# A change to a kernel

A Trainium2 kernel in Tile. Each change is traced through the code before it is run; then its result is given, and at the end why.

## The inputs

The reference program's inputs, by name, type and shape:

~~~text
x: float32 [16, 256, 256]
ctx_1024: float32 [16, 120, 256]
g_xattn: float32 [1]
g_ffn: float32 [1]
L0_xattn_pe: float32 [512, 64]
L0_xattn_W_in: float32 [256, 256]
L0_xattn_b_in: float32 [256]
L0_xattn_g_ln: float32 [256]
L0_xattn_beta_ln: float32 [256]
L0_xattn_Wp1: float32 [64, 320]
L0_xattn_bp1: float32 [320]
L0_xattn_Wp2: float32 [320, 256]
L0_xattn_bp2: float32 [256]
L0_xattn_a: float32 [1]
L0_xattn_g1: float32 [256]
L0_xattn_be1: float32 [256]
L0_xattn_W1a: float32 [256, 512]
L0_xattn_b1a: float32 [512]
L0_xattn_W1b: float32 [512, 256]
L0_xattn_b1b: float32 [256]
L0_xattn_g2: float32 [256]
L0_xattn_be2: float32 [256]
L0_xattn_W2a: float32 [256, 512]
L0_xattn_b2a: float32 [512]
L0_xattn_W2b: float32 [512, 256]
L0_xattn_b2b: float32 [256]
L0_ffn_Wm: float32 [256, 256]
L0_ffn_bm: float32 [256]
L0_ffn_expert_emb: float32 [32, 16]
L0_ffn_W1: float32 [16, 32, 128]
L0_ffn_b1: float32 [16, 128]
L0_ffn_W2: float32 [16, 128, 32]
L0_ffn_b2: float32 [16, 32]
L0_ffn_Wo: float32 [256, 256]
L0_ffn_bo: float32 [256]
~~~

## The kernel

This version passes the check below. Parts that the changes do not touch are left out, as marked.

~~~python
from contextlib import ExitStack
from functools import partial
from itertools import chain
import concourse.bass as bass
import concourse.tile as tile
from concourse import mybir
from concourse.masks import make_identity
from concourse._compat import with_exitstack
FP = mybir.dt.float32
FR = mybir.dt.float32r
I32 = mybir.dt.int32
AF = mybir.ActivationFunctionType
ALU = mybir.AluOpType
AX = mybir.AxisListType
PSUM = bass.MemoryType.PSUM
DRAM = bass.MemoryType.DRAM
P = 128
B, L, D = 16, 256, 256
S = 120
SH = S // 2
SQ = SH // 2
LF = 512
DPOS = 64
DP1 = DPOS + D
DFF = 2 * D
NM = DFF // P
H, HD, E, I = 8, 32, 16, 128
NT = B * L // P
NB = 8
TB = 512
EPS = 1e-5
PW = 320
CH = 8
NK = P // CH
KST = 3 * HD + 2
GE = 2
AHEAD = 2
COPIES = 4
LOG2E = 1.4426950408889634
MAGIC = 1.5 * 2**23 + 127
EXP2 = (-0.00132646, 0.00967162, -0.05550735, 0.2402224, -0.69314698)
NH = 3
WIN = L + SQ
N1 = 4
FINISH = 8 * 3 * D
ROUTE = 12 * TB + 6 * TB
MLP = 24 * TB + 12 * NM * D
IDLE = 2 * TB
PARTS = 1, 1, 1
HALVES = ("turn", "first", "turn", "first"), ("conv", "second", "conv", "second")
PREPARE = 20
LAG = 2
LOAD = E + 2
LASTS = 20, 20
SWITCH = 16, 16
COLS, at = {}, 0
# ... lines 57 to 62 left out
NCOL = at
ROWS_Z = {n: i * D for i, n in enumerate(("b_in", "g_ln", "beta_ln"))}
ROWS = {n: i * D for i, n in enumerate(("b1b", "b2b", "bo"))}
NROW = 3 * D
# ... lines 67 to 70 left out
):
    nc = tc.nc
    dram = ctx.enter_context(tc.tile_pool(name="dram", bufs=1, space=DRAM))
    base = ctx.enter_context(tc.tile_pool(name="base", bufs=1))
    const = ctx.enter_context(tc.tile_pool(name="const", bufs=1))
    small = ctx.enter_context(tc.tile_pool(name="small", bufs=2))
    x_tiles = x.rearrange("(t p) d -> p t d", p=P)
    out_tiles = out.rearrange("(t p) d -> p t d", p=P)
    cv = const.tile([P, NCOL], FP, name="cv")
    ident = const.tile([P, P], FP, name="ident")
    rev = const.tile([P, E], FP, name="rev")
    Y = const.tile([P, NT, D], FP, name="Y")
    mv1 = const.tile([P, NT, 2], FP, name="mv1")
    mv2 = const.tile([P, NT, 2], FP, name="mv2")
    mv3 = const.tile([P, NT, 2], FP, name="mv3")
    def col(name, i=0, n=P):
        c = COLS[name] + i
        return cv[0:n, c : c + 1]
    def scalar(name, func):
        t = const.tile([P, 1], FP, name=f"s_{name}")
        nc.scalar.activation(t, col(name), func)
        return t
    def split(hi, lo, src, scale, eng=None):
        eng = eng or nc.vector
        eng.tensor_scalar(hi, src, scale, None, ALU.mult)
        nc.vector.scalar_tensor_tensor(lo, src, scale, hi.bitcast(FP), ALU.mult, ALU.subtract)
    def rsqrt_eps(*args, **kwargs):
        gen = rsqrt_some(*args, **kwargs)
        try:
            while True:
                next(gen)
        except StopIteration as e:
            return e.value
    def rsqrt_some(name, v, n, parts=P, twice=False, pool=small, bufs=2):
        m = 2 * n if twice else n
        ve, r, t = (
            pool.tile([P, m], FP, name=f"{name}_{k}", tag=f"{name}_{k}", bufs=bufs)[0:parts]
            for k in ("ve", "r", "t")
        )
        nc.vector.tensor_scalar(ve[:, 0:n], v, EPS, None, ALU.add)
        if twice:
            nc.vector.tensor_scalar(ve[:, n:], v, 1 + EPS, EPS * EPS, ALU.mult, ALU.add)
        nc.vector.tensor_scalar(
            t.bitcast(I32), ve.bitcast(I32), 1, None, ALU.arith_shift_right
        )
        nc.vector.tensor_scalar(
            r.bitcast(I32), t.bitcast(I32), -1.0, float(0x5F3759DF), ALU.mult, ALU.add
        )
        for _ in range(3):
            yield
            nc.vector.scalar_tensor_tensor(t, r, -0.5, r, ALU.mult, ALU.mult)
            nc.vector.tensor_tensor(t, t, ve, ALU.mult)
            nc.vector.scalar_tensor_tensor(r, t, 1.5, r, ALU.add, ALU.mult)
        return r
    def stats(mv, i, src, parts=P):
        st = small.tile([P, 6], FP, name="bn", tag="bn", bufs=4)[0:parts]
        nc.vector.bn_stats(st, src)
        nc.vector.bn_aggr(mv[0:parts, i, :], st)
    def offset(mean, r, n):
        off = small.tile([P, n], FP, name="off", tag=f"off{n}", bufs=4)
        nc.vector.scalar_tensor_tensor(off, mean, -1.0, r, ALU.mult, ALU.mult)
        return off
    def normed(dst, src, mv, t0, r, off=None):
        mean = mv[:, t0 : t0 + 4, 0]
        for j in range(4):
            c = slice(j, j + 1)
            if off is not None:
                nc.scalar.activation(
                    dst[:, j, :], src[:, j, :], AF.Identity, bias=off[:, c], scale=r[:, c]
                )
            else:
                nc.vector.tensor_scalar(
                    dst[:, j, :], src[:, j, :], mean[:, c], r[:, c], ALU.subtract, ALU.mult
                )
    def parted(dst, src, row, n):
        for j in range(0, 4, 4 // n):
            k = slice(j, j + 4 // n)
            nc.gpsimd.tensor_tensor(
                dst[:, k, :], src[:, k, :], row.unsqueeze(1).to_broadcast([P, 4 // n, D]), ALU.add
            )
    def three(out, pairs):
        n = len(pairs)
        for i, ((l_hi, l_lo), (r_hi, r_lo)) in enumerate(pairs):
            for j, (l, r) in enumerate(((l_hi, r_hi), (l_hi, r_lo), (l_lo, r_hi))):
                nc.tensor.matmul(
                    out=out, lhsT=l, rhs=r, start=(i == 0 and j == 0),
                    stop=(i == n - 1 and j == 2),
                )
    def shift_through(ps, w, be, b, dst):
        for m in range(NM):
            for k in range(2):
                nc.tensor.matmul(
                    out=ps[:, m : m + 1], lhsT=w[:, k, bass.ts(m, P)], rhs=col(be, k),
                    start=(k == 0), stop=(k == 1),
                )
            yield
        c = COLS[b]
        nc.vector.tensor_tensor(dst, ps[:, 0:NM], cv[:, c : c + NM], ALU.add)
    def pair(pool, name, shape, bufs=1):
        return tuple(
            pool.tile(shape, FR, name=f"{name}_{k}", tag=f"{name}_{k}", bufs=bufs)
            for k in ("hi", "lo")
        )
    def turn(job, bank, place=None):
        job.nt = place or pair(base, "nt", [P, 2, TB])
        for k in range(2):
            ps = bank("turn")
            for j in range(4):
                nc.tensor.transpose(ps[:, bass.ts(j, P)], job.n[:, j, bass.ts(k, P)], ident)
            hi, lo = (t[:, k] for t in job.nt)
            nc.scalar.copy(hi, ps)
            nc.vector.tensor_tensor(lo, ps, hi.bitcast(FP), ALU.subtract)
            yield 4 * P
    def project(ps, job, w, m):
        hi, lo = job.nt
        c = bass.ts(m, P)
        three(ps, [((w[0][:, k, c], w[1][:, k, c]), (hi[:, k], lo[:, k])) for k in range(2)])
    behind = {}
    def first(job, bank, w, b, bh, by_table):
        job.s = []
        for m in range(NM):
            ps = bank("first")
            project(ps, job, w, m)
            if job.room:
                hi, lo, f = job.room(m)
            else:
                hi, lo = pair(s_in[0], "s", [P, TB], s_in[1])
                f = base.tile([P, TB], FP, name="silu", tag="silu", bufs=2)
            job.s.append((hi, lo))
            if by_table:
                nc.scalar.activation(hi, ps, AF.Silu, bias=b[:, m : m + 1])
                behind["act"] = nc.scalar.activation(f, ps, AF.Silu, bias=b[:, m : m + 1])
            else:
                nc.scalar.activation(f, ps, AF.Tanh, bias=bh[:, m : m + 1], scale=0.5)
                nc.vector.tensor_scalar(f, f, 0.5, 0.5, ALU.mult, ALU.add)
                nc.vector.scalar_tensor_tensor(f, ps, b[:, m : m + 1], f, ALU.add, ALU.mult)
                nc.vector.tensor_copy(hi, f)
            eng = nc.vector if by_table and m >= NM // 2 else nc.gpsimd
            ins = eng.tensor_tensor(lo, f, hi.bitcast(FP), ALU.subtract)
            if eng is nc.gpsimd:
                behind["pool"] = ins
            yield 6 * TB
    def second(job, bank, v, done, wide, bias=None):
        s = job.s
        def part(ps, j2, j, k, halves, whole):
            c = bass.ts(2 * j2 + j, P)
            for i, (l, r) in halves:
                nc.tensor.matmul(
                    out=ps[:, j, :], lhsT=s[k][l][:, c], rhs=v[r][:, k],
                    start=(k == 0 and i == 0 and not (whole and (j or bias))),
                    stop=(k == NM - 1 and i == 2 and not (whole and not j)),
                )
        halves = tuple(enumerate(((0, 0), (0, 1), (1, 0))))
        def two():
            return bank("second").rearrange("p (j d) -> p j d", j=2)
        if wide:
            both = [two(), two()]
            if bias:
                for ps in both:
                    nc.tensor.matmul(
                        out=ps, lhsT=bias[0], rhs=bias[1].unsqueeze(1).to_broadcast([2 * HD, 2, D]),
                        start=True, stop=False,
                    )
            for k in range(NM):
                for h in (halves[:2], halves[2:]):
                    for j in range(4):
                        part(both[j // 2], j // 2, j % 2, k, h, True)
                if k < NM - 1:
                    yield
            for j2 in range(2):
                done(j2, both[j2])
            yield
            return
        for j2 in range(2):
            ps = two()
            for j in range(2):
                for k in range(NM):
                    part(ps, j2, j, k, halves, False)
                if j == 0:
                    yield 3 * NM * D
            done(j2, ps)
            yield 3 * NM * D
    class Mlp2:
        def __init__(self, i, room=None):
            self.i, self.room = i, room
        def norms(self):
            t0 = 4 * self.i
            for j in range(4):
                stats(mv2, t0 + j, Y[:, t0 + j, :])
            self.r = rsqrt_eps("r2", mv2[:, t0 : t0 + 4, 1], 4)
        def load(self):
            t0 = 4 * self.i
            self.x = base.tile([P, 4, D], FP, name="xr", tag="xr")
            nc.sync.dma_start(self.x, x_tiles[:, t0 : t0 + 4, :])
        def prep(self):
            t0 = 4 * self.i
            self.n = base.tile([P, 4, D], FP, name="n", tag="n")
            normed(self.n, Y[:, t0 : t0 + 4, :], mv2, t0, self.r)
        def stream(self):
            t0 = 4 * self.i
            nc.vector.scalar_tensor_tensor(
                self.x, Y[:, t0 : t0 + 4, :], tgx, self.x, ALU.mult, ALU.add
            )
            parted(self.x, self.x, tb2b, PARTS[0])
        def first(self, bank):
            return first(self, bank, w2, b2f, b2h, self.i < 2)
        def second(self, bank):
            t0 = 4 * self.i
            def done(j2, ps):
                y = Y[:, t0 + 2 * j2 : t0 + 2 * j2 + 2, :]
                nc.vector.scalar_tensor_tensor(
                    y, ps, tgx, self.x[:, 2 * j2 : 2 * j2 + 2, :], ALU.mult, ALU.add
                )
                for j in (t0 + 2 * j2, t0 + 2 * j2 + 1):
                    stats(mv3, j, Y[:, j, :])
            return second(self, bank, v2, done, self.i < 2)
# ... lines 287 to 301 left out
    NG = 4 * H
    grp = [P, NG, E]
    g_d = {}
    class Route:
        def __init__(self, i):
            self.i = i
        def norms(self):
            t0 = 4 * self.i
            self.r = rsqrt_eps("r3", mv3[:, t0 : t0 + 4, 1], 4)
        def prep(self):
            t0 = 4 * self.i
            y = Y[:, t0 : t0 + 4, :]
            self.n = base.tile([P, 4, D], FP, name="n", tag="n")
            normed(self.n, y, mv3, t0, self.r)
        def shift(self):
            y = Y[:, 4 * self.i : 4 * self.i + 4, :]
            parted(y, y, tbo, PARTS[2])
        def first(self, bank):
            self.t = pair(route, "t", [P, 2, TB])
            self.td = dram.tile([2, 2, P, TB], FP, name="t_d", tag="t_d", bufs=2)
            for q in range(2):
                hi, lo = (t[:, q] for t in self.t)
                ps = bank("first")
                project(ps, self, wm, q)
                nc.scalar.activation(hi, ps, AF.Identity, bias=col("bm", q))
                nc.vector.scalar_tensor_tensor(
                    lo, ps, col("bm", q), hi.bitcast(FP), ALU.add, ALU.subtract
                )
                for k, t in enumerate((hi, lo)):
                    nc.sync.dma_start(self.td[q, k], t.bitcast(FP))
                yield 6 * TB
        def second(self, bank):
            ps = bank("second")
            pairs = [((bd[0][:, q], bd[1][:, q]), tuple(t[:, q] for t in self.t)) for q in range(2)]
            three(ps, pairs)
            yield from self.choose(ps)
        def choose(self, ps):
            lg = route.tile([P, TB], FP, name="gt", tag="gt")
            nc.vector.transpose(lg, ps)
            lg = lg.rearrange("p (g e) -> p g e", e=E)
            def t3(name):
                return route.tile(grp, FP, name=name, tag=name)
            def t2(name):
                return small.tile([P, NG], FP, name=name, tag=name, bufs=1)
            def wide(t):
                return t.unsqueeze(2).to_broadcast(grp)
# ... lines 348 to 354 left out
            if self.i:
                yield from exp(d, ex, c, one)
            else:
                nc.scalar.activation(ex, d, AF.Exp)
            yield
# ... lines 360 to 384 left out
            gt = route.tile([P, TB], FP, name="gt", tag="gt")
            nc.vector.transpose(gt, self.ex.rearrange("p g e -> p (g e)"))
            yield
            gd = dram.tile([H, COPIES, E, TB], FP, name="g_d", tag="g_d", bufs=2)
            for k in range(COPIES):
                nc.sync.dma_start(gd[:, k], gt)
            g_d[self.i] = gd
    def some(gen, n=1):
        for _ in range(n):
            next(gen, None)
    def fetch_gates(n, t):
        per = 2 * E // GE
        i, q, e = n // per, n % per // (E // GE), n % (E // GE) * GE
        src = bass.AP(
            tensor=g_d[i].tensor, offset=g_d[i].offset + (4 * q * COPIES * E + e) * TB,
            ap=[[E * TB, 4 * COPIES], [0, HD // COPIES], [1, GE * TB]],
        )
        nc.sync.dma_start(t.rearrange("p e t -> p (e t)"), src)
    def load_stacks(i, td):
        for q in range(2):
            t = stacks[(2 * i + q) % 3]
            for part, k in enumerate((0, 1, 0)):
                nc.sync.dma_start(
                    t[bass.ts(part, HD)].bitcast(FP), td[q, k].rearrange("(h r) t -> r h t", r=HD)
                )
    with ExitStack() as ph:
        banks = {
            name: ph.enter_context(tc.tile_pool(name=f"b_{name}", bufs=2, space=PSUM))
            for name in ("turn", "first", "second", "conv")
        }
        def bank(name):
            return banks[name].tile([P, TB], FP, name=f"b_{name}", tag=f"b_{name}")
        early = ph.enter_context(tc.tile_pool(name="early", bufs=2, side="right"))
        s_in = early, NM + 2
        cst = ph.enter_context(ExitStack())
        conv_p = cst.enter_context(tc.tile_pool(name="conv_p", bufs=1, side="right"))
        front_st = ph.enter_context(ExitStack())
        front = front_st.enter_context(tc.tile_pool(name="front", bufs=1))
        zn = conv_p.tile([P, P // 2, 2, 3 * B], FP, name="zn")
        w1 = tuple(early.tile([P, 2, DFF], FR, name=f"w1_{k}", bufs=1) for k in ("hi", "lo"))
        v1 = tuple(early.tile([P, NM, D], FR, name=f"v1_{k}", bufs=1) for k in ("hi", "lo"))
        filt_d = dram.tile([D, 2 * PW], FP, name="filt_d")
        xs, hankel = {}, {}
        bc = front.tile([P, NROW], FP, name="bc", bufs=1)
        def row(name):
            return bc[:, ROWS[name] : ROWS[name] + D]
        def load_x(i):
            xs[i] = early.tile([P, 4, D], FP, name="xb", tag="xb", bufs=3)
            queue = nc.gpsimd if 2 <= i <= N1 else nc.sync
            queue.dma_start(xs[i], x_tiles[:, 4 * i : 4 * i + 4, :])
        def hank_tile():
            return conv_p.tile([P, CH * WIN], FP, name="hk", tag="hk", bufs=NH)
        def load_hankel(n):
            t = hank_tile().rearrange("p (c w) -> p c w", c=CH)
            for g in range(2):
                for par in range(2):
                    src = bass.AP(
                        tensor=filt_d.tensor,
                        offset=filt_d.offset + (g * P + n * CH) * 2 * PW + par * PW,
                        ap=[[1, SQ], [2 * PW, CH], [1, WIN]],
                    )
                    o = g * P // 2 + par * SQ
                    nc.sync.dma_start(t[o : o + SQ], src)
            hankel[n] = t
        def staged(src, k, n, queue):
            t = early.tile([P, 4 * D], FP, name="stage", tag="stage", bufs=2)
            t = t.rearrange("p (k n) -> p k n", n=n)[:, 0:k]
            queue.dma_start(t, src)
            return t
# ... lines 454 to 458 left out
        wp2 = f2[:, LF + DP1 : LF + DP1 + 3 * D].rearrange("p (m d) -> p m d", m=3)
        nc.sync.dma_start(cv, cols)
        nc.sync.dma_start(pe_sb, pe_t)
        nc.sync.dma_start(wp1, Wp1)
        nc.sync.dma_start(wp2[:, 0:2, :], Wp2[0 : 2 * P, :].rearrange("(c p) n -> p c n", p=P))
        nc.sync.dma_start(wp2[0:DPOS, 2, :], Wp2[2 * P : DP1, :])
        w_in = front.tile([P, 2, D], FP, name="w_in")
        nc.scalar.dma_start(w_in, W_in.rearrange("(c p) n -> p c n", p=P))
# ... lines 467 to 473 left out
        def load_ctx(g):
            nc.scalar.dma_start(ctx_sb[g], ctx_r[:, :, bass.ts(g, 4 * P)])
        load_ctx(0)
        b_in = front.tile([P, D], FP, name="b_in")
        nc.gpsimd.memset(b_in, 0.0)
        nc.scalar.dma_start(b_in[0:1], rows_z[0:D].unsqueeze(0))
        gz = front.tile([P, 2, P], FP, name="gz")
# ... lines 481 to 501 left out
        ones = front.tile([P, 8 * TB // P], FR, name="ones")
        nc.gpsimd.memset(ones.bitcast(FP), 1.0)
        nc.scalar.copy(ones, ones.bitcast(FP))
        unit = dram.tile([P, 8 * TB // P], FP, name="unit")
        nc.scalar.dma_start(unit, ones.bitcast(FP))
        pick = early.tile([2 * HD, P], FR, name="pick", bufs=1)
# ... lines 508 to 512 left out
        def two_parts(t, src):
            nc.vector.tensor_copy(t, src[0 : 2 * HD])
            nc.vector.tensor_tensor(t[low], src[low], t[low].bitcast(FP), ALU.subtract)
        one_row = front.tile([P, P // 2], FP, name="one_row")
        nc.gpsimd.memset(one_row, 0.0)
        nc.gpsimd.memset(one_row[0:1], 1.0)
        both = front.tile([P, P], FP, name="both")
# ... lines 520 to 525 left out
        for w in (w_in[:, 0], w_in[:, 1], b_in[0:1]):
            n = w.shape[0]
            mean = front.tile([P, 1], FP, name="w_mean", tag="w_mean", bufs=3)[0:n]
# ... lines 529 to 531 left out
        b1_in = early.tile([2 * HD, D], FR, name="b1_in", bufs=1)
        two_parts(b1_in, row("b1b"))
        nc.gpsimd.memset(zn[:, :, :, B : 2 * B], 0.0)
        filt = front.tile([P, 2, 2, PW], FP, name="filt")
# ... lines 536 to 539 left out
        nea = const.tile([P, 1], FP, name="nea")
# ... lines 541 to 568 left out
        class Context:
            def __init__(self, half):
                self.half = half
            def product(self):
                self.ss = front.tile([P, 16], FP, name="ss", tag="ss", bufs=2)
                for t in range(4):
# ... lines 575 to 591 left out
                    sq = front.tile([P, 4, P], FP, name="sq", tag="sq")
# ... lines 593 to 598 left out
            def norm(self):
                var = bank("turn")[:, 0:16]
                nc.tensor.matmul(out=var, lhsT=both, rhs=self.ss, start=True, stop=True)
                rz = rsqrt_eps("rz", var, 16, pool=front)
                for j in range(16):
                    b, k = 8 * self.half + j // 2, j % 2
                    nc.vector.scalar_tensor_tensor(
                        zn[:, :, k, b : b + 2 * B + 1 : 2 * B],
                        z_sb[:, 4 * self.half + j // 4, j % 4].rearrange("p (r e) -> p r e", e=2),
                        rz[:, j : j + 1], gz[:, 1].rearrange("p (r e) -> p r e", e=2),
                        ALU.mult, ALU.add,
                    )
# ... lines 611 to 613 left out
        def roots(first, last):
            for _ in some_roots(first, last):
                pass
        def some_roots(first, last):
            n, t = 4 * (last - first), slice(4 * first, 4 * last)
            r = yield from rsqrt_some(f"r1{first}", mv1[:, t, 1], n, twice=True, pool=early, bufs=1)
            both = [(r[:, k : k + n], offset(mv1[:, t, 0], r[:, k : k + n], n)) for k in (n, 0)]
            for i in range(first, last):
                c = bass.ts(i - first, 4)
                root[i] = [(r[:, c], off[:, c]) for r, off in both]
        def early_roots():
            for first, last in ((2, N1), (N1, NB)):
                for i in range(first, last):
                    t = conv_p.tile([P, 4, D], FP, name="xt", tag="xt", bufs=2)
                    nc.gpsimd.dma_start(t, x_tiles[:, 4 * i : 4 * i + 4, :])
                    for j in range(4):
                        stats(mv1, 4 * i + j, t[:, j, :])
                        if j % 2:
                            yield
                yield from some_roots(first, last)
                yield
        class Mlp1:
            room = None
            def __init__(self, i):
                self.i = i
            def norms(self):
                i = self.i
                if i + 1 < NB and i + 1 not in xs:
                    load_x(i + 1)
                self.x = xb = xs.pop(i)
                if i < 2:
                    for j in range(4):
                        stats(mv1, 4 * i + j, xb[:, j, :])
                    roots(i, i + 1)
            def prep(self):
                i, t0, xb = self.i, 4 * self.i, self.x
                (r_n, off_n), (r_x, off_x) = root[i]
                self.n = early.tile([P, 4, D], FP, name="n1", tag="n1")
                normed(self.n, xb, mv1, t0, r_n, off_n if i > N1 else None)
                normed(xb, xb, mv1, t0, r_x, off_x)
            def first(self, bank):
                return first(self, bank, w1, b1f, None, True)
            def second(self, bank):
                def done(j2, ps):
                    nonlocal done_b
                    xb = self.x[:, 2 * j2 : 2 * j2 + 2, :]
                    t = 4 * self.i + 2 * j2
                    y = Y[:, t : t + 2, :]
                    d = done_k * CH
                    def part(t, c):
                        return t.rearrange("p j (g d) -> p j g d", g=2)[:, :, :, c]
                    was, to_be = slice(0, d), slice(d, P)
                    if d:
                        x_c, y_c = part(xb, was), part(y, was)
                        nc.vector.tensor_tensor(x_c, part(ps, was), x_c, ALU.add)
                        nc.gpsimd.tensor_tensor(y_c, x_c, y_c, ALU.mult)
                    if d < P:
                        nc.vector.tensor_tensor(
                            part(y, to_be), part(ps, to_be), part(xb, to_be), ALU.add
                        )
                    done_b += 1
                return second(self, bank, v1, done, True, (pick, b1_in))
        y4 = Y.rearrange("p (b h) (g d) -> p h b g d", h=2, g=2)
        turned = {}
        def conv_mm(n):
            hk = hankel.pop(n)
            outs = [bank("conv") for g in range(2)]
            t = conv_p.tile([P, 2, L], FP, name="cvs", tag="cvs", bufs=2)
# ... lines 682 to 715 left out
        def conv():
            for k in range(NK):
                conv_mm(k)
                if k:
                    conv_turn(k - 1)
                yield
            conv_turn(NK - 1)
            yield
        b1f, b2f, b2h = (const.tile([P, NM], FP, name=n) for n in ("b1f", "b2f", "b2h"))
        def folded(t, g, be, b, w, f):
            for _ in shift_through(bank("first"), t, be, b, f):
                yield
            for k in range(2):
                split(w[0][:, k], w[1][:, k], t[:, k], col(g, k))
# ... lines 730 to 737 left out
        for _ in turn(m0, bank):
# ... lines 739 to 742 left out
        for _ in m0.first(bank):
            pass
        tb2b = const.tile([P, D], FP, name="tb2b")
        nc.vector.tensor_scalar(tb2b, row("b2b"), tgx, None, ALU.mult)
        tbo = const.tile([P, D], FP, name="tbo")
        nc.vector.tensor_scalar(tbo, row("bo"), tgf, None, ALU.mult)
        front_st.close()
        late = ctx.enter_context(tc.tile_pool(name="late", bufs=1))
        w2 = pair(late, "w2", [P, 2, DFF])
        v2 = pair(late, "v2", [P, NM, D])
        def halves(parts, src):
            with tc.issue_after(behind["act"].ins):
                nc.scalar.copy(parts[0], src)
            with tc.issue_after(behind["pool"].ins):
                nc.gpsimd.tensor_tensor(parts[1], src, parts[0].bitcast(FP), ALU.subtract)
        def early_weights():
            t = staged(W2a.rearrange("(c p) n -> p c n", p=P), 2, DFF, nc.gpsimd)
            yield from folded(t, "g2", "be2", "b2a", w2, b2f)
            nc.vector.tensor_scalar(b2h, b2f, 0.5, None, ALU.mult)
            yield
            t = staged(W2b.rearrange("(c p) n -> p c n", p=P), NM, D, nc.gpsimd)
            halves(v2, t)
            yield
        def units(t):
            nc.sync.dma_start(
                t[3 * HD : KST].rearrange("p h t -> p (h t)").bitcast(FP),
                unit.rearrange("(r p) c -> r (p c)", r=2),
            )
        def late_weights():
            def parts(dst, src):
                nc.scalar.copy(dst[0], src)
                nc.gpsimd.tensor_tensor(dst[1], src, dst[0].bitcast(FP), ALU.subtract)
            t_wm = staged(Wm.rearrange("(c p) n -> p c n", p=P), 2, D, nc.sync)
            t = early.tile([P, 4 * D], FP, name="stage", tag="stage", bufs=2)
            t = t.rearrange("p (q c) -> p q c", c=P)[:, 0:2]
            nc.gpsimd.memset(t, 0.0)
            for q in range(2):
                for g in range(4):
                    nc.sync.dma_start(t[bass.ts(g, HD), q, bass.ts(4 * q + g, E)], emb)
            yield
            parts(wm, t_wm)
            parts(bd, t)
            yield
            ts = []
            for q in range(2):
                ee = slice(8 * q, 8 * q + 8)
                t = early.tile([P, 4 * D], FP, name="stage", tag="stage", bufs=2)
                t = t.rearrange("p (e i) -> p e i", i=I)[0:KST]
                for g in range(3):
                    nc.sync.dma_start(t[bass.ts(g, HD)], W1[ee].rearrange("e h i -> h e i"))
                for k in range(2):
                    nc.sync.dma_start(
                        t[3 * HD + k : 3 * HD + k + 1], b1[ee].unsqueeze(0)
                    )
                ts.append((wst[0:KST, ee], t))
            nc.sync.dma_start(w2s, W2.rearrange("e i o -> i e o"))
            yield
            low, top = slice(2 * HD, KST), slice(3 * HD, 3 * HD + 1)
            for w, t in ts:
                nc.scalar.copy(w, t)
                nc.gpsimd.tensor_tensor(w[low], t[low], w[low].bitcast(FP), ALU.subtract)
            for w, t in ts:
                nc.scalar.copy(w[top], t[top])
            yield
            t = staged(Wo.rearrange("(c p) n -> p c n", p=P), 2, D, nc.sync)
            yield
            parts(wo, t)
            yield
        jobs = [m0] + [Mlp1(i) for i in range(1, NB)]
        side, weights, since = conv(), chain(early_roots(), early_weights()), 0
        def mixed(gen, n=9):
            nonlocal since
            for _ in range(n):
                if next(gen, gen) is gen:
                    break
                since += 1
                if since % 2 == 0:
                    some(side)
                some(weights)
        def mlps1(first, last):
            for n in range(first, last):
                job, nxt, soon = (jobs[k] if k < NB else None for k in (n, n + 1, n + 2))
                if soon:
                    soon.norms()
                rest = job.second(bank)
                mixed(rest, 1)
                if nxt:
                    mixed(turn(nxt, bank))
                ahead = nxt.first(bank) if nxt else iter(())
                for gen in (rest, ahead, rest, ahead):
                    mixed(gen, 1)
                mixed(rest)
                if soon and n < last - 1:
                    soon.prep()
                mixed(ahead)
        jobs[1].norms()
        jobs[1].prep()
        mlps1(0, N1)
        some(side, NK + 1)
        cst.close()
        late2 = ctx.enter_context(tc.tile_pool(name="late2", bufs=1))
        route = ctx.enter_context(tc.tile_pool(name="route", bufs=1))
        wm = pair(late2, "wm", [P, 2, D])
        bd = pair(late2, "bd", [P, 2, P])
        wst = late2.tile([P, E, I], FR, name="wst")
        wo = pair(late2, "wo", [P, 2, D])
        w2s = late2.tile([I, E, HD], FP, name="w2s")
        stacks = [late2.tile([P, 4, TB], FR, name=f"stack{k}") for k in range(3)]
        ctx.enter_context(tc.manual_schedule())
        def last_bank(_):
            return bank("conv")
        def room(m):
            f = route.tile([P, TB], FP, name="silu0", tag=("c", "d")[m % 2])
            return stacks[0][:, m], stacks[1][:, m], f
        place = tuple(stacks[2][:, 2 * k : 2 * k + 2] for k in range(2))
        def whole(*gens):
            for gen in gens:
                for _ in gen:
                    pass
        mlp20, mlp21, route0 = Mlp2(0, room), Mlp2(1), Route(0)
        weights = late_weights()
        some(weights)
        mlp20.load()
        mlp20.norms()
        mlp20.prep()
        jobs[5].prep()
        some(weights)
        whole(jobs[4].second(bank))
        whole(turn(mlp20, last_bank, place))
        whole(turn(jobs[5], bank))
        mlp20.stream()
        some(weights)
        whole(mlp20.first(last_bank))
        some(weights)
        whole(mlp20.second(last_bank))
        for t in stacks[:2]:
            units(t)
        route0.norms()
        route0.prep()
        whole(jobs[5].first(bank))
        jobs[6].norms()
        jobs[6].prep()
        whole(turn(route0, last_bank, place))
        route0.shift()
        rest = jobs[5].second(bank)
        some(rest, 2)
        whole(route0.first(last_bank))
        whole(rest)
        some(weights)
        def behind_it():
            yield from turn(jobs[6], bank)
            yield from jobs[6].first(bank)
            jobs[7].norms()
            jobs[7].prep()
            yield from jobs[6].second(bank)
            yield from turn(jobs[7], bank)
            yield from jobs[7].first(bank)
            mlp21.load()
            mlp21.norms()
            mlp21.prep()
            yield from jobs[7].second(bank)
            yield from turn(mlp21, bank)
            mlp21.stream()
            yield from mlp21.first(bank)
            yield from mlp21.second(bank)
        rest = behind_it()
        for n, _ in enumerate(route0.second(last_bank)):
            if n == 0:
                load_stacks(0, route0.td)
            some(rest)
        first_gates = [stacks[2][:, 2 * k : 2 * k + 2].bitcast(FP) for k in range(2)]
        for n, t in enumerate(first_gates):
            fetch_gates(n, t)
        whole(rest)
        whole(weights)
    with ExitStack() as ph:
        hps_p, eo_p, aux_p = (
            ph.enter_context(tc.tile_pool(name=name, bufs=2, space=PSUM))
            for name in ("hps", "eo", "aux")
        )
        exps = ph.enter_context(tc.tile_pool(name="exps", bufs=1, side="right"))
        combs, gates, due, now = {}, {}, {}, 0
        def later(d, f, *args):
            due.setdefault(now + d, []).append(partial(f, *args))
        def spawn(d, gen):
            def go():
                if next(gen, gen) is not gen:
                    later(1, go)
            later(d, go)
        def bank():
            return aux_p.tile([P, TB], FP, name="aux", tag="aux")
        def load_gates(n):
            t = exps.tile([P, GE, TB], FP, name="gates", tag="gates", bufs=AHEAD + 1)
            fetch_gates(n, t)
            gates[n] = t
        def hidden(i, q, e, g2):
            st = stacks[(2 * i + q) % 3]
            ps = hps_p.tile([I, 2, TB], FP, name="hps", tag="hps")
            for g in range(2):
                nc.tensor.matmul(
                    out=ps[:, g, :], lhsT=wst[0:KST, e, :], rhs=st[0:KST, 2 * g2 + g, :],
                    start=True, stop=True,
                )
            t = exps.tile([I, 2, TB], FP, name="hid", tag="hid", bufs=6)
            nc.scalar.activation(t, ps, AF.Gelu)
            return t
        def combine(n, i, q, e, hid):
# ... lines 950 to 952 left out
            eo = eo_p.tile([P, TB], FP, name="eo", tag="eo")
            for g in range(4):
                nc.tensor.matmul(
                    out=eo[bass.ts(g, HD)], lhsT=w2s[:, e, :], rhs=hid[g // 2][:, g % 2, :],
                    start=True, stop=True,
                )
            if e == 0:
                combs[i, q] = exps.tile([P, TB], FP, name="comb", tag="comb", bufs=2)
            comb = combs[i, q]
            to = comb if e == 0 else exps.tile([P, TB], FP, name="part", tag="part", bufs=2)
# ... lines 963 to 965 left out
            if e == E - 1:
                later(2, parts_of, i, q, comb)
        def parts_of(i, q, comb):
            high, low = combs[i, q] = pair(exps, "split", [P, TB], 2)
            nc.vector.tensor_copy(high, comb)
            eng = nc.gpsimd if i + 1 < NB else nc.vector
            eng.tensor_tensor(low, comb, high.bitcast(FP), ALU.subtract)
        def finish(i):
            for j2 in range(2):
                ps = bank().rearrange("p (j d) -> p j d", j=2)
                for j in range(2):
                    c = bass.ts(2 * j2 + j, P)
                    three(ps[:, j, :], [
                        (tuple(t[:, c] for t in combs[i, q]), (wo[0][:, q], wo[1][:, q]))
                        for q in range(2)
                    ])
                    if j:
                        later(1, finished, i, j2, ps)
                    yield
        def finished(i, j2, ps):
            t0 = 4 * i + 2 * j2
            yy = Y[:, t0 : t0 + 2, :]
            nc.vector.scalar_tensor_tensor(yy, ps, tgf, yy, ALU.mult, ALU.add)
            later(1, nc.sync.dma_start, out_tiles[:, t0 : t0 + 2, :], yy)
        def half(ps, job, w, m, k):
            hi, lo = job.nt
            c = bass.ts(m, P)
            for j, (l, r) in enumerate(((0, hi), (1, hi), (0, lo))):
                nc.tensor.matmul(
                    out=ps, lhsT=w[l][:, k, c], rhs=r[:, k],
                    start=(k == 0 and j == 0), stop=(k == 1 and j == 2),
                )
        def heads(job):
            job.t = pair(route, "t", [P, 2, TB])
            job.td = dram.tile([2, 2, P, TB], FP, name="t_d", tag="t_d", bufs=2)
            for q in range(2):
                ps = bank()
                for k in range(2):
                    half(ps, job, wm, q, k)
                    if k:
                        later(1, headed, job, q, ps)
                    yield
        def headed(job, q, ps):
            hi, lo = (t[:, q] for t in job.t)
            nc.scalar.activation(hi, ps, AF.Identity, bias=col("bm", q))
            nc.vector.scalar_tensor_tensor(
                lo, ps, col("bm", q), hi.bitcast(FP), ALU.add, ALU.subtract
            )
            for k, t in enumerate((hi, lo)):
                later(1 + k, nc.sync.dma_start, job.td[q, k], t.bitcast(FP))
        def logits(job):
            ps = bank()
            for q in range(2):
                rs = tuple(t[:, q] for t in job.t)
                for j, (l, r) in enumerate(((0, 0), (0, 1), (1, 0))):
                    nc.tensor.matmul(
                        out=ps, lhsT=bd[l][:, q], rhs=rs[r], start=(q == 0 and j == 0),
                        stop=(q == 1 and j == 2),
                    )
                if q:
                    spawn(1, job.choose(ps))
                yield
        def layer(job):
            job.s = []
            for m in range(NM):
                ps = bank()
                for k in range(2):
                    half(ps, job, w2, m, k)
                    if k:
                        later(1, silu, job, m, ps)
                    yield
        def silu(job, m, ps):
            f, u = (base.tile([P, TB], FP, name=n, tag="silu", bufs=2) for n in ("silu", "u"))
            nc.scalar.activation(f, ps, AF.Tanh, bias=b2h[:, m : m + 1], scale=0.5)
            nc.scalar.activation(u, ps, AF.Identity, bias=b2h[:, m : m + 1], scale=0.5)
            hi, lo = pair(exps, "s", [P, TB], NM)
            job.s.append((hi, lo))
            nc.vector.scalar_tensor_tensor(f, f, 1.0, u, ALU.add, ALU.mult)
            nc.vector.tensor_copy(hi, f)
            nc.gpsimd.tensor_tensor(lo, f, hi.bitcast(FP), ALU.subtract)
        def layer2(job):
            for j2 in range(2):
                ps = bank().rearrange("p (j d) -> p j d", j=2)
                for j in range(2):
                    c = bass.ts(2 * j2 + j, P)
                    for k in range(NM):
                        for i, (l, r) in enumerate(((0, 0), (0, 1), (1, 0))):
                            nc.tensor.matmul(
                                out=ps[:, j, :], lhsT=job.s[k][l][:, c], rhs=v2[r][:, k],
                                start=(k == 0 and i == 0), stop=(k == NM - 1 and i == 2),
                            )
                        if k == NM - 1 and j:
                            later(1, gated, job, j2, ps)
                        if k % 2:
                            yield
        def gated(job, j2, ps):
            t0 = 4 * job.i + 2 * j2
            nc.vector.scalar_tensor_tensor(
                Y[:, t0 : t0 + 2, :], ps, tgx, job.x[:, 2 * j2 : 2 * j2 + 2, :], ALU.mult, ALU.add
            )
            for j in range(2):
                later(1, stats, mv3, t0 + j, Y[:, t0 + j, :])
        def norm_some(job, mv, j):
            t0 = 4 * job.i + j
            for k in range(2):
                nc.vector.tensor_scalar(
                    job.n[:, j + k, :], Y[:, t0 + k, :], mv[:, t0 + k, 0:1],
                    job.r[:, j + k : j + k + 1], ALU.subtract, ALU.mult,
                )
        def lay_some(job, j):
            if not j:
                t = exps.tile([P, 4, D], FP, name="laid", tag="laid")
                job.lay = t.rearrange("p j d -> p (j d)")
            v = job.lay.rearrange("p (b j t) -> p b j t", j=4, t=HD)
            for k in range(j, j + 2):
                nc.vector.transpose(v[:, :, k, :], job.n[:, k, :])
            if j:
                later(1, lay_down, job)
        def lay_down(job):
            job.laid = dram.tile([2 * P, TB], FP, name="laid_d", tag="laid_d", bufs=4)
            for a in range(4):
                nc.sync.dma_start(
                    job.laid.rearrange("(b i) (a c) -> a i b c", i=HD, a=4)[a],
                    job.lay[bass.ts(a, HD)].rearrange("p (b c) -> p b c", c=P),
                )
        def normal(job, mv):
            job.n = base.tile([P, 4, D], FP, name="n", tag="n")
            norm_some(job, mv, 0)
            yield
            norm_some(job, mv, 2)
            lay_some(job, 0)
            yield
            lay_some(job, 2)
        def fetch(job):
            t = base.tile([P, 4, D], FP, name="n", tag="n")
            job.turned = t.rearrange("p j d -> p (j d)").rearrange("p (k c) -> p k c", k=2)
            nc.sync.dma_start(job.turned, job.laid.rearrange("(k f) c -> f k c", k=2))
        def split_laid(job):
            job.nt = pair(base, "nt", [P, 2, TB])
            for k in range(2):
                hi, lo = (t[:, k].rearrange("p (j a t) -> p j a t", j=4, t=HD) for t in job.nt)
                src = job.turned[:, k].rearrange("p (a j t) -> p j a t", j=4, t=HD)
                nc.vector.tensor_copy(hi, src)
                nc.gpsimd.tensor_tensor(lo, src, hi.bitcast(FP), ALU.subtract)
                yield
        def stream(job):
            t0 = 4 * job.i
            job.x = base.tile([P, 4, D], FP, name="xr", tag="xr")
            nc.sync.dma_start(job.x, x_tiles[:, t0 : t0 + 4, :])
            for _ in range(3):
                yield
            for j in range(0, 4, 2):
                v = job.x[:, j : j + 2, :]
                nc.vector.scalar_tensor_tensor(
                    v, Y[:, t0 + j : t0 + j + 2, :], tgx, v, ALU.mult, ALU.add
                )
                yield
                nc.gpsimd.tensor_tensor(
                    v, v, tb2b.unsqueeze(1).to_broadcast([P, 2, D]), ALU.add
                )
        def shifted(job):
            for j in range(4):
                t = 4 * job.i + j
                nc.gpsimd.tensor_tensor(Y[:, t, :], Y[:, t, :], tbo, ALU.add)
                yield
        def early_stats():
            for t in range(12, NT):
                stats(mv2, t, Y[:, t, :])
                if t % 2:
                    yield
            r = yield from rsqrt_some("r2", mv2[:, 12:NT, 1], NT - 12)
            for i in range(3, NB):
                mlps[i].r = r[:, 4 * i - 12 : 4 * i - 8]
        routes = {i: Route(i) for i in range(1, NB)}
        mlps = {i: Mlp2(i) for i in range(2, NB)}
        def begun(i):
            a, m, m3 = routes.get(i + 1), mlps.get(i + 2), mlps.get(i + 3)
            if i == 0:
                at = {"split": 0, "heads": range(2, 6), "logits": (7, 8)}
                yield (3,), partial(fetch, m)
                yield (6,), partial(spawn, 0, split_laid(m))
                yield (9,), partial(spawn, 0, stream(m))
                yield (1,), partial(spawn, 0, early_stats())
                yield range(9, 17), layer(m)
                yield range(18, 26), layer2(m)
            else:
                at = {"split": 5, "heads": range(7, 11), "logits": (11, 12)}
                if a:
                    yield (2,), partial(fetch, a)
                    yield (15,), partial(spawn, 0, shifted(a))
                if m:
                    yield range(0, 4), layers.pop(i + 2)
                    yield (8,), partial(spawn, 0, stream(m))
                    yield range(18, 26), layer2(m)
                yield (4, 5, 13, 14), finish(i - 1)
            if a:
                yield (at["split"],), partial(spawn, 0, split_laid(a))
                yield at["heads"], heads(a)
                yield at["logits"], logits(a)
                if i == 0:
                    yield (E - LAG + 1,), lambda: units(stacks[2])
                yield (E - LAG + 1,), lambda: load_stacks(i + 1, a.td)
            if m:
                yield (28,), lambda: spawn(0, rooted(routes[i + 2]))
            if m3:
                yield (8 + 8 * (not i),), partial(spawn, 0, normal(m3, mv2))
                yield (22,), partial(fetch, m3)
                yield (25,), partial(spawn, 0, split_laid(m3))
                layers[i + 3] = layer(m3)
                yield range(28, 32), layers[i + 3]
        layers = {}
        def rooted(job):
            job.norms()
            yield
            yield from normal(job, mv3)
        def before():
            nonlocal now
            a, m = routes[1], mlps[2]
            for j in range(4):
                stats(mv2, 8 + j, Y[:, 8 + j, :])
            m.r = rsqrt_eps("r2", mv2[:, 8:12, 1], 4)
            a.norms()
            for job, mv in ((a, mv3), (m, mv2)):
                whole(normal(job, mv))
                now += 1
                run_due()
                later(1, fetch, job) if job is a else None
            whole(shifted(a))
            now += 1
            run_due()
        def run_due():
            for f in due.pop(now, ()):
                f()
        now = -9
        gates.update(enumerate(first_gates))
        per = 2 * E
        steps = [(i, q, e) for i in range(NB) for q in range(2) for e in range(E)]
        hids = {n: [hidden(*steps[n], g2) for g2 in range(2)] for n in range(LAG)}
        before()
        for n, step in enumerate(steps):
            now = n
            i, s = n // per, n % per
            if s == 0:
                at_step = {}
                for when, what in begun(i):
# ... lines 1211 to 1218 left out
            if n % GE == GE - 1 and n // GE + AHEAD < len(steps) // GE:
                load_gates(n // GE + AHEAD)
            run_due()
            for what in at_step.get(s, ()):
                if callable(what):
                    what()
                else:
                    next(what)
            run_due()
        for _ in range(2):
            now += 1
            run_due()
        whole(finish(NB - 1))
        for _ in range(3):
            now += 1
            run_due()
def kernel(**inputs):
    import numpy as np
    import concourse.bacc as bacc
    from concourse.bass_utils import run_bass_kernel_spmd
    given = {k: np.asarray(v) for k, v in inputs.items()}
    xa = {k[len("L0_xattn_") :]: v for k, v in given.items() if k.startswith("L0_xattn_")}
    ff = {k[len("L0_ffn_") :]: v for k, v in given.items() if k.startswith("L0_ffn_")}
    cols = np.zeros((P, NCOL), np.float32)
    def put(name, v):
        v = v.reshape(-1, v.shape[-1]) if v.ndim > 1 else v.reshape(-1, min(P, v.shape[0]))
        cols[: v.shape[1], COLS[name] : COLS[name] + v.shape[0]] = v.T
    put("bp1", xa["bp1"][: 2 * P])
# ... lines 1247 to 1250 left out
    put("b2", np.tile(ff["b2"], (1, P // HD)))
# ... lines 1252 to 1277 left out
    for name, a in args.items():
        a = np.ascontiguousarray(a)
        arrays[f"in_{name}"] = a
        aps.append(
            nc.dram_tensor(
# ... lines 1283 to 1285 left out
    aps.append(nc.dram_tensor("out_0", (B * L, D), FP, kind="ExternalOutput").ap())
# ... lines 1287 to 1291 left out
~~~

## The check

Each version is built for the chip and then run in the instruction-level simulator with its race detector on. The run must end, and the outputs must be finite and agree with the reference within bounds. A version can fail by a data race, a semaphore race, a deadlock, NaN or inf, wrong values, a read of memory that it has not written, or a refusal by the build. The simulator fills memory that was never written with NaN and refuses most reads of bytes that still belong to an earlier tile. Tile gives a tile its slot at its first write; tiles of one tag take their slots in the order in which the code first writes them, while other ready work may be reordered; a deadlock over slots is found when the kernel is built. The race detector takes semaphore waits and drains, with what follows from them, as order. Queue order serves between TensorE's matmuls and transposes, except in the row-tile case below; on another engine it does not order a compute instruction's write after an earlier compute instruction's read, whatever the distance. It also counts as data races, when nothing orders them, two engines on one PSUM bank and 32-partition quadrant, reads included; two matmuls from different row tiles of one tiling mode into one bank and quadrant; and two Pool instructions in which different Q7 cores both read or both write the same 16 partitions, the cores being counted from each operand's start partition. A wait on an engine's compute instruction covers its earlier compute instructions. Most reads of SBUF or PSUM bytes last written under another tensor's name are refused, padding included.

## Change 1, to the kernel above

~~~diff
--- before.py
+++ after.py
@@ -407,6 +407,23 @@
                 nc.sync.dma_start(
                     t[bass.ts(part, HD)].bitcast(FP), td[q, k].rearrange("(h r) t -> r h t", r=HD)
                 )
+    def lay_some(job, j):
+        v = job.lay.rearrange("p j d -> p (j d)").rearrange("p (b j t) -> p b j t", j=4, t=HD)
+        for k in range(j, j + 2):
+            nc.vector.transpose(v[:, :, k, :], job.n[:, k, :])
+    def lay_down(job):
+        job.laid = dram.tile([2 * P, TB], FP, name="laid_d", tag="laid_d", bufs=4)
+        for a in range(4):
+            nc.sync.dma_start(
+                job.laid.rearrange("(b i) (a c) -> a i b c", i=HD, a=4)[a],
+                job.lay[bass.ts(a, HD)]
+                .rearrange("p j d -> p (j d)")
+                .rearrange("p (b c) -> p b c", c=P),
+            )
+    def fetch(job):
+        t = base.tile([P, 4, D], FP, name="n", tag="n")
+        job.turned = t.rearrange("p j d -> p (j d)").rearrange("p (k c) -> p k c", k=2)
+        nc.sync.dma_start(job.turned, job.laid.rearrange("(k f) c -> f k c", k=2))
     with ExitStack() as ph:
         banks = {
             name: ph.enter_context(tc.tile_pool(name=f"b_{name}", bufs=2, space=PSUM))
@@ -860,6 +877,8 @@
                 for _ in gen:
                     pass
         mlp20, mlp21, route0 = Mlp2(0, room), Mlp2(1), Route(0)
+        routes = {i: Route(i) for i in range(1, NB)}
+        mlps = {i: Mlp2(i) for i in range(2, NB)}
         weights = late_weights()
         some(weights)
         mlp20.load()
@@ -900,11 +919,29 @@
             mlp21.load()
             mlp21.norms()
             mlp21.prep()
-            yield from jobs[7].second(bank)
+            rest = jobs[7].second(bank)
+            for _ in range(2):
+                next(rest)
+                yield
             yield from turn(mlp21, bank)
             mlp21.stream()
             yield from mlp21.first(bank)
+            m = mlps[2]
+            m.norms()
+            m.prep()
+            lay(m)
+            yield from rest
             yield from mlp21.second(bank)
+            a = routes[1]
+            a.norms()
+            a.prep()
+            lay(a)
+            fetch(a)
+        def lay(job):
+            job.lay = early.tile([P, 4, D], FP, name="n1", tag="n1")
+            for j in (0, 2):
+                lay_some(job, j)
+            lay_down(job)
         rest = behind_it()
         for n, _ in enumerate(route0.second(last_bank)):
             if n == 0:
@@ -1072,34 +1109,16 @@
                     job.n[:, j + k, :], Y[:, t0 + k, :], mv[:, t0 + k, 0:1],
                     job.r[:, j + k : j + k + 1], ALU.subtract, ALU.mult,
                 )
-        def lay_some(job, j):
-            if not j:
-                t = exps.tile([P, 4, D], FP, name="laid", tag="laid")
-                job.lay = t.rearrange("p j d -> p (j d)")
-            v = job.lay.rearrange("p (b j t) -> p b j t", j=4, t=HD)
-            for k in range(j, j + 2):
-                nc.vector.transpose(v[:, :, k, :], job.n[:, k, :])
-            if j:
-                later(1, lay_down, job)
-        def lay_down(job):
-            job.laid = dram.tile([2 * P, TB], FP, name="laid_d", tag="laid_d", bufs=4)
-            for a in range(4):
-                nc.sync.dma_start(
-                    job.laid.rearrange("(b i) (a c) -> a i b c", i=HD, a=4)[a],
-                    job.lay[bass.ts(a, HD)].rearrange("p (b c) -> p b c", c=P),
-                )
         def normal(job, mv):
             job.n = base.tile([P, 4, D], FP, name="n", tag="n")
             norm_some(job, mv, 0)
             yield
             norm_some(job, mv, 2)
+            job.lay = exps.tile([P, 4, D], FP, name="laid", tag="laid")
             lay_some(job, 0)
             yield
             lay_some(job, 2)
-        def fetch(job):
-            t = base.tile([P, 4, D], FP, name="n", tag="n")
-            job.turned = t.rearrange("p j d -> p (j d)").rearrange("p (k c) -> p k c", k=2)
-            nc.sync.dma_start(job.turned, job.laid.rearrange("(k f) c -> f k c", k=2))
+            later(1, lay_down, job)
         def split_laid(job):
             job.nt = pair(base, "nt", [P, 2, TB])
             for k in range(2):
@@ -1136,17 +1155,16 @@
             r = yield from rsqrt_some("r2", mv2[:, 12:NT, 1], NT - 12)
             for i in range(3, NB):
                 mlps[i].r = r[:, 4 * i - 12 : 4 * i - 8]
-        routes = {i: Route(i) for i in range(1, NB)}
-        mlps = {i: Mlp2(i) for i in range(2, NB)}
         def begun(i):
             a, m, m3 = routes.get(i + 1), mlps.get(i + 2), mlps.get(i + 3)
             if i == 0:
-                at = {"split": 0, "heads": range(2, 6), "logits": (7, 8)}
-                yield (3,), partial(fetch, m)
-                yield (6,), partial(spawn, 0, split_laid(m))
+                at = {"split": 2, "heads": range(4, 8), "logits": (8, 9)}
+                yield (4,), partial(fetch, m)
+                yield (8,), partial(spawn, 0, split_laid(m))
+                yield (15,), partial(spawn, 0, shifted(a))
                 yield (9,), partial(spawn, 0, stream(m))
                 yield (1,), partial(spawn, 0, early_stats())
-                yield range(9, 17), layer(m)
+                yield range(10, 18), layer(m)
                 yield range(18, 26), layer2(m)
             else:
                 at = {"split": 5, "heads": range(7, 11), "logits": (11, 12)}
@@ -1178,30 +1196,13 @@
             job.norms()
             yield
             yield from normal(job, mv3)
-        def before():
-            nonlocal now
-            a, m = routes[1], mlps[2]
-            for j in range(4):
-                stats(mv2, 8 + j, Y[:, 8 + j, :])
-            m.r = rsqrt_eps("r2", mv2[:, 8:12, 1], 4)
-            a.norms()
-            for job, mv in ((a, mv3), (m, mv2)):
-                whole(normal(job, mv))
-                now += 1
-                run_due()
-                later(1, fetch, job) if job is a else None
-            whole(shifted(a))
-            now += 1
-            run_due()
         def run_due():
             for f in due.pop(now, ()):
                 f()
-        now = -9
         gates.update(enumerate(first_gates))
         per = 2 * E
         steps = [(i, q, e) for i in range(NB) for q in range(2) for e in range(E)]
         hids = {n: [hidden(*steps[n], g2) for g2 in range(2)] for n in range(LAG)}
-        before()
         for n, step in enumerate(steps):
             now = n
             i, s = n // per, n % per
~~~

### Trace

1. Hunks in order.
   - Hunk 1 moves `lay_some`, `lay_down` and `fetch` to function level. `job.lay` is now a 3-D tile, flattened at use. They touch DRAM tag `laid_d` (4) and `base` tag `n` (1).
   - Hunk 2 creates `routes` and `mlps` in the first phase.
   - Hunk 3 rewrites the tail of `behind_it`. Two trips of `jobs[7].second` run before `turn(mlp21)`, and the rest follows `mlp21.first`. `mlps[2]` and `routes[1]` are normalised and laid through `early` tag `n1`, and `fetch(routes[1])` is issued. Tags touched include `s`, `n`, `n1`, and bank `b_second`.
   - Hunk 4 removes the local helpers. `normal` allocates `laid` itself and schedules `lay_down`.
   - Hunk 5 retimes `begun(0)`: split 2, heads 4..7, logits 8 and 9, fetch 4, split of m 8, layer 10..17, shifted 15.
   - Hunk 6 removes `before()`, its calls and `now = -9`.

2. Names. `lay` is defined after `behind_it` but before `rest = behind_it()`, and the generator body runs only once `rest` is advanced, so the closure cell is filled. `rest`, `m` and `a` are assigned inside the generator and are local there. `base`, `dram` and `HD` precede the moved functions. `later` is now used only inside `normal`, which is in the second phase. `now` starts at 0 from `combs, gates, due, now = {}, {}, {}, 0`, and nothing calls `later` before `now = n`. Closed.

3. Shapes. `job.lay` is `[P, 4, D]`. `"p j d -> p (j d)"` gives 1024 columns, and `"p (b j t)"` with j=4, t=32 gives b=8. `v[:, :, k, :]` is 8 by 32 against 256 in `job.n[:, k, :]`. `job.lay[bass.ts(a, HD)]` is 32 partitions by 4 by 256, flattened to 1024 and then 8 by 128. The DRAM side `a i b c` with a fixed is 32, 8, 128. Same operands as the removed code.

4. Tag `s`: `s_in = early, NM + 2` gives 6 slots per tag. `jobs[7].first` holds four, and `mlp21.first` wants four more (`mlp21.room` is None), eight in all. Is this a slot deadlock? `jobs[7].second` is wide. The first `next(rest)` issues the bias matmuls and k=0, yielding because 0 < 3; the second issues k=1 and yields. So every reader of s0 and s1 is written before `mlp21.first`. Its m=0 and m=1 take the two slots not held by job 7, which `jobs[6].second` has finished with; m=2 and m=3 take those of job 7's s0 and s1. The s2 and s3 of job 7 stay held until `yield from rest`. Total live: 2 + 4 = 6. It fits with none to spare, and no reader of a reclaimed slot comes later in the code.

5. Bank `b_second` has two buffers. `both = [two(), two()]` of job 7 holds both across `turn(mlp21)` and `mlp21.first`. Those use `b_turn` and `b_first`; `route0.second(last_bank)` uses `b_conv`. `mlp21.second` asks for two banks only after `yield from rest` has run `done` for both. Can a foreign `start` spoil the open groups? The Trainium skill's PSUM page confines the clearing to the bank and quadrants written, and no other matmul writes these two banks meanwhile. Closed.

6. Does job 7's late ending hurt data? Its `done` writes Y tiles 28..31. `mlp21` uses tiles 4..7 and `mlps[2].norms` tiles 8..11, finished by jobs 1 and 2 and by `conv` in `mlps1(0, N1)`. `self.x` of job 7 is still held, but no later `load_x` runs. `early_stats` reads 28..31 in the second phase, after `whole(rest)`. Closed.

7. Tag `n1` in `early` has two slots. First writes end: job 6, job 7, lay of m, lay of a. Lay of m takes job 6's slot, whose reader `turn(jobs[6])` is earlier; lay of a takes job 7's, read by `turn(jobs[7])`, also earlier. No n1 tile follows. When `early` closes, the last readers are the `lay_down` DMAs, and `exps` tiles over those bytes wait on their release. Those DMAs wait only on earlier work, so no cycle forms.

8. Tag `n`, one slot. Order: mlp21.n (read by `turn(mlp21)`), m.n (read by `lay(m)`), a.n (read by `lay(a)`), then the fetch tile of a. Each has its last reader before the next first write. After the phase change the next is `fetch(m)` at step 4. `split_laid(a)` is spawned at 2 with `later(0, ...)`: k=0 in the second `run_due` of step 2, k=1 in the first `run_due` of step 3. Both reads precede step 4. `split_laid(m)` runs at 8 and 9, and `normal(m3)` first writes `n` at 16. Closed.

9. DRAM `laid_d`: m and a each allocate a tile of it. `lay_down` for a=0..3 writes all 32-partition groups, and `fetch` reads the whole tile `(k f) c`. The DMA page warns that one queue does not order a read after a write, so a semaphore must. Both name the same Tile-managed tile, whose dependencies are tracked. Every byte is written: a, i, b, c cover 4·32·8·128 = 131072 = 256·512.

10. Values. `a.norms()` reads mv3 tiles 4..7 after `mlp21.second` has run its `stats(mv3, ...)`. `a.prep` reads Y 4..7 before `shifted(a)` adds `tbo` at step 15, as the removed order also had it. Y 4..7 is next consumed by `finish(1)`, in i=2 from step 6 on, after the shift. `Mlp2.norms` gives m its mv2 and r, replacing the stats in `before`. `normed` without `off` computes on VectorE (x - mean)·r, the same formula as `norm_some`.

11. Timetable of i=0. Tag `nt`: a's pair is written at 2 and 3, read by `heads` at 4..7, then m's pair is written at 8 and 9 and read by `layer` from 10. `range(10, 18)` gives the eight trips of 4 m by 2 k. The last `silu` is due at 18, run by the first `run_due`, before `layer2` starts at 18 and indexes `job.s`. Logits: t[0] is set at 6 and t[1] by `headed` at 8; they are read at 8 and 9.

12. `aux` has two banks. Allocations through step 22: heads 4, 6; logits 8; layer 10, 12, 14, 16; layer2 18, 22. Readers: 6, 8; the choose transpose at 10; then 12, 14, 16, 18. Logits at 8 takes the bank read at 6; layer at 10 the one read at 8; layer at 12 the one read at 10; layer2 at 18 the one read at 16, and at 22 the one read at 18. No allocation precedes its release.

13. Later deadlines. Head DMAs to `td` fall due by 9 and 10, before `load_stacks(1, a.td)` at 15. `choose` starts at 10 and must set `g_d[1]` before `load_gates(16)`, issued at n=29. Parts of `choose` are left out; for i≥1 it starts at 13 under the same deadline, so 10 leaves more room. `mlps[3].r` from `early_stats` keeps its start.

14. Weighing. No new SBUF tile or new tag appears, and every operand stays on an engine that used it. The riskiest access is the `s` tag at exactly six live tiles, closed by the two `next(rest)` calls issuing k=0 and k=1 before `mlp21.first`. Second is the single `n` slot at step 4, closed by the split at 2 and 3. The forecast is that the version passes; what remains is the unseen part of `choose` and the six-slot margin.

Verdict before the run: it passes the check (chance of passing: 88 in 100).

### Result

The version passed the check. It also gave the right result on a Trainium2 chip.

## Why change 1 passed

A near version deadlocked:

~~~text
DeadlockException: Deadlock detected!
Tile b_second_3032 (needed by I-3034, InstMatmult from kernel.py::218) is waiting for a slot of tag 'b_second' (without tag= or offset=, a tile's tag is its name) of pool 'b_second' (bufs=2); all of that tag's slots are held by b_second_2892, b_second_2893.
If the tiles on a line above must be live at the same time, raise bufs= for their tag or give some of them another tag.
  line 1288, in kernel: with tile.TileContext(nc, schedule_with_timeline_sim=True) as tc:
~~~

From that version to this one:

~~~diff
--- before.py
+++ after.py
@@ -931,6 +931,6 @@
             m.prep()
             lay(m)
+            yield from rest
             yield from mlp21.second(bank)
-            yield from rest
             a = routes[1]
             a.norms()
~~~

The place that could most easily have broken is tag `b_second`, with `bufs=2`. `jobs[7].second(bank)` is wide, so `both = [two(), two()]` takes both banks. After two `next(rest)` calls it has issued only k = 0 and k = 1. The banks come free only through the readers in `done(j2, both[j2])`, which run after k = 3. `mlp21` has i = 1, so `return second(self, bank, v2, done, self.i < 2)` is wide too and needs two banks of its own. The new line `yield from rest`, placed before `yield from mlp21.second(bank)`, writes job 7's remaining matmuls and both `done` calls first.

The near version had those two lines the other way round. Its message shows an `InstMatmult` waiting for `b_second_3032` while all slots are held by `b_second_2892` and `b_second_2893`. By the code those are job 7's pair, and the waiter is `mlp21.second`'s first matmul: no other job has `b_second` tiles open or asks for them there. The readers that would free the slots stood later in the code, and under `tc.manual_schedule()` each engine issues its instructions in the order written. The rule that a tag's tiles are first written in code order comes from the check's statement; that a slot comes free only after its tile's accesses is how Tile releases a tile; the message gives the full tag. That deadlock was found while building, so nothing reached a chip.

The trace in hindsight. Step 5 decided it: `mlp21.second` asks for two banks "only after `yield from rest` has run `done` for both". Step 2 is false in "`later` is now used only inside `normal`": `spawn`, `heads`, `layer`, `finish` and others call it too, but all of them stand in the second phase, so its conclusion holds. Step 7 is false in "the last readers are the `lay_down` DMAs": `whole(weights)` follows `whole(rest)`, and its `parts(wo, t)` reads a `stage` tile of `early` later; no cycle follows from that. Step 14 is false in "No new SBUF tile": `lay` calls `early.tile` twice, though under the existing tag `n1`. Step 14 ranks `s` first, while the near run broke on `b_second`. The pass settles the six-slot margin of `s` and the single slot of `n` for the build. Steps 12 and 13 rest partly on left-out lines of `choose`; the chip run gave the right result.

To carry over. Under `tc.manual_schedule()`, when a generator that holds every slot of a PSUM tag is suspended and other work is moved in between, check that its remaining matmuls and the readers that free its banks are written before the next job asks for that tag.
